# A change to a kernel

A Trainium2 kernel in Tile for eight cores. Each change is traced through the code before it is run; then its result is given, and at the end why.

## The inputs

From the reference program:

~~~python
kernel_name = 'mk_vit_tower_cls_d1_tok_img768_r4_fcd72c'
~~~

The reference program's inputs, by name, type and shape, before any split over the cores:

~~~text
x: bfloat16 [4, 3, 512, 192]
cls_tok: bfloat16 [1, 1, 192]
L0_tok_freq_bands: bfloat16 [6]
L0_tok_W: bfloat16 [192, 6912]
L0_attn_w_qkv: bfloat16 [192, 768]
L0_attn_temp: bfloat16 [12, 1]
L0_attn_w_out: bfloat16 [768, 192]
L0_attn_b_out: bfloat16 [192]
L0_ffn_gate_w: bfloat16 [8, 192]
L0_ffn_shared_gate: bfloat16 [2, 768, 192]
L0_ffn_shared_up: bfloat16 [2, 768, 192]
L0_ffn_shared_down: bfloat16 [2, 192, 768]
L0_ffn_routed_gate: bfloat16 [8, 768, 192]
L0_ffn_routed_up: bfloat16 [8, 768, 192]
L0_ffn_routed_down: bfloat16 [8, 192, 768]
~~~

## The kernel

This version passes the check below.

~~~python
import math
from contextlib import ExitStack
import ml_dtypes
import numpy as np
import concourse.bass as bass
from concourse import mybir
BF = mybir.dt.bfloat16
F32 = mybir.dt.float32
I32 = mybir.dt.int32
I16 = mybir.dt.int16
ACT = mybir.ActivationFunctionType
OP = mybir.AluOpType
AX = mybir.AxisListType
PSUM = bass.MemoryType.PSUM
GROUP = [list(range(8))]
NT = 257
CLS = 128
SLOTS = 120
NF = 6
W_PIECES = ((0,), (1,), (2,), (3,), (4, 5))
SIN_SCALE = float(np.nextafter(np.float32(2.0 * math.pi / 65536.0), np.float32(0.0)))
def input_shard_spec():
    r = ("core_a", "core_b", "hbm")
    return {
        "L0_tok_W": ("hbm", None),
        "L0_ffn_routed_gate": (r, None, None),
        "L0_ffn_routed_up": (r, None, None),
        "L0_ffn_routed_down": (r, None, None),
        "L0_ffn_shared_gate": ("core_a", ("core_b", "hbm"), None),
        "L0_ffn_shared_up": ("core_a", ("core_b", "hbm"), None),
        "L0_ffn_shared_down": (None, r, None),
    }
def _tables():
    bf = ml_dtypes.bfloat16
    core = np.zeros((8, 128, 90), np.float32)
    for r in range(8):
        core[r, :, 0] = 1.0 - (r % 2)
        core[r, :, 1 + (r & ~1)] = 1.0
        core[r, :, 1 + (r | 1)] = 1.0
        core[r, :, 9 + (r ^ 1)] = 1.0
        core[r, :, 17] = -30000.0 * (r % 2)
    cb = np.zeros((128, 801), np.float32)
    hs = np.zeros((12, 768), np.float32)
    cb[:, 0:128] = np.triu(np.ones((128, 128)), 1)
    cb[:, 128:256] = 1.0
    cb[:, 256:384] = np.arange(128)[None, :] + 1
    cb[:, 256 + SLOTS - 1] = -1.0
    cb[:, 384 + SLOTS - 1] = 1.0
    cb[:, 512:769] = np.arange(257)[None, :]
    rw = np.zeros((128, 2, 8, 2), np.float32)
    for t in range(2):
        rw[:, t, :, 0] = (np.arange(128) + 129 * t)[:, None]
    cb[:, 769:801] = rw.reshape(128, 32)
    for k in range(6):
        for p in range(128):
            head = (6 * p + k) // 64
            hs[head, k * 128 + p] = 1.0
            core[:, p, 18 + k * 12 + head] = 1.0
    return core, cb.astype(bf), np.eye(128).astype(bf), hs.astype(bf)
def kernel(tc, ins, outs):
    nc = tc.nc
    out = outs[0][:]
    ins = {k: v[:] for k, v in ins.items()}
    core_np, cb_np, id_np, hs_np = _tables()
    core_t = nc.inline_tensor(core_np, "core_tab")
    cb_t = nc.inline_tensor(cb_np, "const_bf")
    hs_t = nc.inline_tensor(hs_np, "const_hs")
    id_t = nc.inline_tensor(id_np, "const_id")
    pid = nc.sync.partition_id()
    me = nc.vector.partition_id()
    peer = nc.s_assert_within(
        nc.vector.snap(me + 1 - (me % 2) * 2), 0, 7, skip_runtime_bounds_check_because="r ^ 1 of a core index"
    )
    with (
        tc.sbuf_pool(name="keep", bufs=1) as kp,
        tc.sbuf_pool(name="work", bufs=2) as wk,
    ):
        early = ExitStack()
        ep_ = early.enter_context(tc.sbuf_pool(name="early", bufs=1))
        def T(shape, dt, name):
            return kp.tile(shape, dt, name=name)
        def E(shape, dt, name):
            return ep_.tile(shape, dt, name=name)
        keep = tc.keep_in_program_order
        keep(nc.scalar.preload_act_table_set("natural_log_exp_and_others"))
        cls = T([1, 192], BF, "cls")
        nc.scalar.dma_start(out=cls[:], in_=ins["cls_tok"].rearrange("a b d -> (a b) d"))
        idt = T([128, 128], BF, "idt")
        nc.scalar.dma_start(out=idt[:], in_=id_t[:])
        fr = T([128, NF], BF, "fr")
        nc.scalar.dma_start(out=fr[:], in_=ins["L0_tok_freq_bands"].unsqueeze(0).to_broadcast([128, NF]))
        xin = E([128, 2, 576], BF, "xin")
        xv = ins["x"].rearrange("b c n d -> (b c n d)").rearrange(
            "(r p t f) -> r p t f", r=8, p=128, t=2
        )
        for cols in (slice(0, 256), slice(256, 576)):
            nc.sync.dma_start(out=xin[:, :, cols], in_=xv[bass.ds(pid, 1), :, :, cols].rearrange("r p t f -> (r p) t f"))
        wn = E([96, 1536], BF, "wn")
        even = nc.s_assert_within(pid - pid % 2, 0, 6, skip_runtime_bounds_check_because="a core index less its low bit")
        nc.sync.dma_start(out=wn[:], in_=ins["L0_tok_W"][:, bass.ds(even * 768, 1536)])
        w4 = E([24, 768], BF, "w4")
        row4 = nc.s_assert_within(even * 12, 0, 72, skip_runtime_bounds_check_because="even is at most 6")
        nc.sync.dma_start(out=w4[:], in_=ins["L0_tok_W"][bass.ds(row4, 24), 6144:6912])
        sgn = E([96, 2, 192], BF, "sgn")
        sun = E([96, 2, 192], BF, "sun")
        sdn = E([24, 2, 768], BF, "sdn")
        nc.sync.dma_start(out=sgn[:], in_=ins["L0_ffn_shared_gate"][0].rearrange("(j p) h -> p j h", p=96))
        nc.sync.dma_start(out=sun[:], in_=ins["L0_ffn_shared_up"][0].rearrange("(j p) h -> p j h", p=96))
        nc.sync.dma_start(out=sdn[:], in_=ins["L0_ffn_shared_down"].rearrange("x h i -> h x i"))
        tabs = T([128, 90], F32, "tabs")
        nc.sync.dma_start(out=tabs[:], in_=core_t[:][bass.ds(pid, 1)].rearrange("r p f -> (r p) f"))
        loads_2, loads_3 = [], []
        def load(group, dst, src):
            group.append(nc.sync.dma_start(out=dst, in_=src))
        wqA = T([128, 768], BF, "wqA")
        wqB = T([128, 768], BF, "wqB")
        wq = ins["L0_attn_w_qkv"]
        cb = T([128, 801], BF, "cb")
        hst = T([12, 768], BF, "hst")
        ng = T([128, 6, 192], BF, "ng")
        nu = T([128, 6, 192], BF, "nu")
        nd = T([96, 2, 768], BF, "nd")
        bo = T([128, 192], BF, "bo")
        temp = T([128, 12], BF, "temp")
        gw = T([8, 192], BF, "gw")
        wo = T([128, 6, 192], BF, "wo")
        load(loads_2, wqA[:], wq[0:128, :])
        load(loads_2, wqB[0:64, :], wq[128:192, :])
        load(loads_2, wqB[64:128, :], wq[128:192, :])
        load(loads_2, temp[:], ins["L0_attn_temp"].rearrange("h o -> o h").to_broadcast([128, 12]))
        load(loads_2, hst[:], hs_t[:])
        load(loads_2, gw[:], ins["L0_ffn_gate_w"][:])
        load(loads_2, bo[:], ins["L0_attn_b_out"].unsqueeze(0).to_broadcast([128, 192]))
        load(loads_2, ng[:], ins["L0_ffn_routed_gate"][0].rearrange("(p a) h -> p a h", a=6))
        load(loads_2, nu[:], ins["L0_ffn_routed_up"][0].rearrange("(p a) h -> p a h", a=6))
        load(loads_3, cb[:], cb_t[:])
        load(loads_3, wo[:], ins["L0_attn_w_out"].rearrange("(p k) o -> p k o", k=6))
        load(loads_3, nd[:], ins["L0_ffn_routed_down"][0].rearrange("(a p) i -> p a i", p=96))
        ident = idt[:]
        tab = tabs[:, 0:18]
        hm = tabs[:, 18:90].rearrange("p (k h) -> p k h", k=6)
        tri = cb[:, 0:128]
        ones = cb[:, 128:256]
        iota1 = cb[:, 256 : 256 + SLOTS]
        last_slot = cb[0:1, 384:512]
        iotat = cb[:, 512:769]
        rw = cb[:, 769:801].rearrange("p (t e j) -> p t e j", t=2, e=8)
        hs = hst[:].rearrange("p (k h) -> p k h", k=6)
        wT = [T([128, 8, 216 * len(ks)], BF, f"wT{i}") for i, ks in enumerate(W_PIECES)]
        ssE = T([128, 8, 6], F32, "ssE")
        mtE = T([128, 8, 12], F32, "mtE")
        shw = [T([128, 8, n], BF, f"shw{i}") for i, n in enumerate((192, 192, 192, 288))]
        rgu = [T([128, 8, 768], BF, f"rgu{i}") for i in range(3)]
        rdn = T([128, 8, 1152], BF, "rdn")
        gat = T([128, 8, 384], BF, "gat")
        gcl = T([1, 8, 192], BF, "gcl")
        filler = T([128, 512], BF, "filler")
        nc.gpsimd.memset(filler[:], 0.0)
        def warm(ps, n):
            for _ in range(n):
                keep(nc.tensor.matmul(ps, filler[:, 0:128], filler[:], start=True, stop=True))
        eps = T([128, 1], F32, "eps")
        nc.vector.memset(eps[:], 1e-5)
        with tc.collective(
            replica_groups=GROUP,
            shared_outs=[w[:] for w in wT + shw + rgu] + [rdn[:], ssE[:], mtE[:], gat[:], gcl[:]],
            sems=16,
        ) as cc, ExitStack() as scopes:
            weights = scopes.enter_context(ExitStack())
            ps_w = weights.enter_context(tc.tile_pool(name="ps_w", bufs=2, space=PSUM))
            psum = weights.enter_context(ExitStack())
            ps_acc = psum.enter_context(tc.tile_pool(name="ps_acc", bufs=2, space=PSUM))
            ps_tr = psum.enter_context(tc.tile_pool(name="ps_tr", bufs=4, space=PSUM))
            def gather(dst, src, sem):
                return cc.remote_dma_broadcast_einops(
                    dst, src, remote_sem=cc.sems[sem], repeat="R p f -> S p R f"
                )
            def rstd_of(var_ap, dst, pin=lambda i: i):
                pin(nc.scalar.activation(dst, var_ap, ACT.Ln, bias=eps[0 : dst.shape[0], :]))
                pin(nc.scalar.activation(dst, dst, ACT.Exp, scale=-0.5))
            def stats(dst, src, pin=lambda i: i):
                st = wk.tile([128, 6], F32, name="bnst", bufs=4)
                np_ = src.shape[0]
                pin(nc.vector.bn_stats(st[0:np_, :], src))
                pin(nc.vector.bn_aggr(dst, st[0:np_, :]))
            def normed(dst, src, mv_, rs_):
                nc.vector.tensor_scalar(dst, src, mv_, rs_, OP.subtract, OP.mult)
            xnAB = T([128, 2, 258], BF, "xnAB")
            xnA, xnB = xnAB[:, 0, :], xnAB[:, 1, :]
            mvc = T([1, 2], F32, "mvc")
            rsc = T([1, 1], F32, "rsc")
            clsn = T([1, 192], BF, "clsn")
            stats(mvc[:], cls[:])
            rstd_of(mvc[:, 1:2], rsc[:])
            keep(nc.scalar.preload_act_table_set("trig_and_small"))
            nc.vector.tensor_scalar(clsn[:], cls[:], mvc[:, 0:1], rsc[:, 0:1], OP.subtract, OP.mult)
            fs = T([128, NF], F32, "fs")
            nc.vector.tensor_scalar(fs[:], fr[:], 65536.0, None, OP.mult)
            ph = T([128, 1], F32, "ph")
            nc.vector.memset(ph[0:64, :], 0.0)
            nc.vector.memset(ph[64:128, :], 16384.0)
            fts = [E([128, 2304], BF, f"ft{k}") for k in range(4)]
            fts += fts[0:2]
            angs = [E([128, 2304], I32, f"ang{k}") for k in range(2)] * 3
            def angle(k, a, b, eng=None, src=None):
                if src is None:
                    src = xT[:, a % 1024 : a % 1024 + b - a] if a < 2048 else xT[:, 1024:1280]
                add = 0.0 if a < 1024 else 16384.0 if a < 2048 else ph[:, 0:1]
                keep((eng or nc.vector).tensor_scalar(
                    angs[k][:, a:b], src, fs[:, k : k + 1], add, OP.mult, OP.add
                ))
            def sine(k, a, b):
                keep(nc.scalar.activation(
                    fts[k][:, a:b], angs[k][:, a:b].bitcast(I16)[:, ::2], ACT.Sin, scale=SIN_SCALE
                ))
            warm(ps_tr.tile([128, 1024], BF, name="tr")[:].bitcast(F32), 5)
            xT = E([128, 1280], BF, "xT")
            xps = []
            for c0, c1 in ((0, 2), (2, 4), (4, 5)):
                pt = ps_tr.tile([128, 1024], BF, name="tr")
                xps.append(pt)
                for c in range(c0, c1):
                    for t in range(2):
                        o = (c - c0) * 256 + t * 128
                        if c < 4:
                            nc.tensor.transpose(pt[:, o : o + 128], xin[:, t, c * 128 : c * 128 + 128], ident)
                        else:
                            nc.tensor.transpose(pt[0:64, o : o + 128], xin[:, t, 512:576], ident)
                            nc.tensor.transpose(pt[64:128, o : o + 128], xin[:, t, 512:576], ident)
            def x_copy(i, c0, c1):
                keep(nc.vector.tensor_copy(xT[:, c0 * 256 : c1 * 256], xps[i][:, 0 : (c1 - c0) * 256]))
            angle(0, 0, 256, src=xps[0][:, 0:256])
            sine(0, 0, 256)
            x_copy(0, 0, 2)
            angle(0, 256, 512)
            sine(0, 256, 512)
            angle(0, 1024, 1536, nc.gpsimd)
            wsend = [E([128, 216 * len(ks)], BF, f"wsend{i}") for i, ks in enumerate(W_PIECES)]
            wps = []
            def w_transpose(i):
                ks = W_PIECES[i]
                n = len(ks)
                pt = ps_tr.tile([128, 1024], BF, name="tr")
                wps.append(pt)
                for b, k in enumerate(ks):
                    for v in range(2):
                        f, j = 6 * v + k, (2 * b + v) * 96
                        nc.tensor.transpose(pt[:, j : j + 96], wn[:, f : f + 1525 : 12], ident[0:96, 0:96])
                for b, k in enumerate(ks):
                    for v in range(2):
                        f, j = 6 * v + k, 192 * n + b * 24
                        nc.tensor.transpose(
                            pt[64 * v : 64 * v + 64, j : j + 24], w4[:, f : f + 757 : 12], ident[0:24, 0:24]
                        )
            def w_send(i):
                sem = (0, 1, 2, 3, 14)[i]
                inc = gather(wT[i][:], wsend[i][:], sem)
                cc.wait_inc(cc.sems[sem], inc, acquire=[wT[i][:]])
            def w_copy(i):
                return keep(nc.vector.tensor_copy(wsend[i][:], wps[i][:, 0 : 216 * len(W_PIECES[i])]))
            hps = [ps_acc.tile([128, 512], F32, name="acc") for _ in range(2)]
            x_copy(1, 2, 4)
            angle(0, 1536, 2048, nc.gpsimd)
            w_transpose(0)
            keep(nc.scalar.copy(wsend[0][:], wps[0][:, 0:216]))
            w_send(0)
            warm(hps[0][:], 3)
            angle(0, 512, 1024)
            sine(0, 1024, 1536)
            sine(0, 512, 1024)
            x_copy(2, 4, 5)
            angle(0, 2048, 2304)
            sine(0, 1536, 2048)
            sine(0, 2048, 2304)
            w_transpose(1)
            w_copy(1)
            w_send(1)
            shp = ps_w.tile([128, 1024], BF, name="trw")
            for j in range(2):
                keep(nc.tensor.transpose(shp[:, j * 96 : j * 96 + 96], sgn[:, j, 0:128], ident[0:96, 0:96]))
                keep(nc.tensor.transpose(shp[:, 192 + j * 96 : 288 + j * 96], sun[:, j, 0:128], ident[0:96, 0:96]))
            for x in range(2):
                for a in range(6):
                    o = 576 + x * 144 + a * 24
                    keep(nc.tensor.transpose(shp[:, o : o + 24], sdn[:, x, a * 128 : a * 128 + 128], ident[0:24, 0:24]))
            for j in range(2):
                keep(nc.tensor.transpose(shp[0:64, 384 + j * 96 : 480 + j * 96], sgn[:, j, 128:192], ident[0:96, 0:96]))
                keep(nc.tensor.transpose(shp[64:128, 384 + j * 96 : 480 + j * 96], sun[:, j, 128:192], ident[0:96, 0:96]))
            angle(1, 0, 1024)
            sine(1, 0, 1024)
            angle(1, 1024, 2048, nc.gpsimd)
            angle(1, 2048, 2304)
            sine(1, 1024, 2304)
            def angles(k):
                angle(k, 0, 1024)
                if k < 4:
                    angle(k, 1024, 2048, nc.gpsimd)
                else:
                    angle(k, 1024, 2048)
                angle(k, 2048, 2304)
            for i in (2, 3, 4):
                w_transpose(i)
                sent = w_copy(i)
                if i < 4:
                    w_send(i)
                if i == 2:
                    angles(2)
            def behind(loads, ins_):
                for one in loads:
                    tc.add_manual_dep(
                        one.ins, ins_.ins.name,
                        mybir.DependencyInfo(mybir.DependencyClass.Sync, mybir.DependencyReason.DATA),
                        reason="keeps the DMA queues free for the exchanges",
                    )
            behind(loads_2, sent)
            shs = T([128, 864], BF, "shs")
            keep(nc.vector.tensor_copy(shs[:], shp[:, 0:864]))
            shared_inc = 0
            for k in range(NF):
                if k > 2:
                    angles(k)
                if k > 1:
                    cuts = {2: (0, 2304), 3: (0, 1024, 2304), 4: (0, 1024, 2304), 5: (0, 1024, 1792, 2304)}[k]
                    for a, b in zip(cuts, cuts[1:]):
                        sine(k, a, b)
                if k == 3:
                    w_send(4)
                for j in {3: (0, 1), 4: (2,), 5: (3,)}.get(k, ()):
                    shared_inc += gather(shw[j][:], shs[:, 192 * j : 192 * j + (288 if j == 3 else 192)], 13)
                i = min(k, 4)
                b, n = W_PIECES[i].index(k), len(W_PIECES[i])
                order = [(c, t) for c in range(9) for t in range(2)]
                if k == NF - 1:
                    order = [(c, t) for t, c0, c1 in ((0, 0, 4), (1, 0, 4), (0, 4, 7), (1, 4, 5), (0, 7, 9), (1, 5, 9)) for c in range(c0, c1)]
                for c, t in order:
                    if c < 8:
                        ch, j = c % 4, (2 * b + c // 4) * 96
                        rhs = wT[i][:, 2 * ch : 2 * ch + 2, j : j + 96]
                    else:
                        rhs = wT[i][:, :, 192 * n + b * 24 : 192 * n + b * 24 + 24].rearrange("p (q h) f -> p h q f", h=2)
                    nc.tensor.matmul(
                        hps[t][:, 0:192],
                        fts[k][:, c * 256 + t * 128 : c * 256 + t * 128 + 128],
                        rhs,
                        start=(k == 0 and c == 0),
                        stop=(k == NF - 1 and c == 8),
                    )
            cc.wait_inc(cc.sems[13], shared_inc, acquire=[w[:] for w in shw])
            rsnd = [T([128, 768], BF, f"rsnd{q}") for q in range(3)]
            dsnd = T([128, 1152], BF, "dsnd")
            def behind_transpose(dst, src, idn):
                keep(nc.tensor.transpose(dst, src, idn))
            raw = {}
            def routed_gate_up(q, pt=None):
                pt = raw[q] = ps_w.tile([128, 1024], BF, name="trw") if pt is None else pt
                for b in range(2):
                    a, o = 2 * q + b, 128 * b
                    behind_transpose(pt[:, o : o + 128], ng[:, a, 0:128], ident)
                    behind_transpose(pt[:, 256 + o : 384 + o], nu[:, a, 0:128], ident)
                for b in range(2):
                    a, o = 2 * q + b, 128 * b
                    behind_transpose(pt[0:64, 512 + o : 640 + o], ng[:, a, 128:192], ident)
                    behind_transpose(pt[64:128, 512 + o : 640 + o], nu[:, a, 128:192], ident)
            def routed_copy(copy, q):
                if q < 3:
                    keep(copy(rsnd[q][:], raw[q][:, 0:768]))
                else:
                    keep(copy(dsnd[:, 576 * (q - 3) : 576 * (q - 2)], raw[q][:, 0:576]))
            def routed_send(q):
                src, dst = (rsnd[q], rgu[q]) if q < 3 else (dsnd, rdn)
                sem = (4, 7, 8, 9)[q]
                inc = gather(dst[:], src[:], sem)
                cc.wait_inc(cc.sems[sem], inc, acquire=[dst[:]])
            def routed_down(hf):
                pt = raw[3 + hf] = ps_w.tile([128, 1024], BF, name="trw")
                for a in range(3):
                    for hh in range(2):
                        o = a * 192 + hh * 96
                        behind_transpose(pt[:, o : o + 96], nd[:, hh, 3 * hf + a : 768 : 6], ident[0:96, 0:96])
            keep(nc.scalar.preload_act_table_set("natural_log_exp_and_others"))
            h0 = T([128, 2, 192], F32, "h0")
            mv = T([128, 2, 2], F32, "mv")
            rs = T([128, 2], F32, "rs")
            xn = T([128, 2, 192], BF, "xn")
            for t in range(2):
                stats(mv[:, t, :], hps[t][:, 0:192], keep)
                rstd_of(mv[:, t, 1:2], rs[:, t : t + 1], keep)
            pc = ps_tr.tile([128, 1024], BF, name="tr")
            behind_transpose(pc[:, 0:1], clsn[:, 0:128], ident[0:1, 0:1])
            behind_transpose(pc[0:64, 2:3], clsn[:, 128:192], ident[0:1, 0:1])
            behind_transpose(pc[64:128, 2:3], clsn[:, 128:192], ident[0:1, 0:1])
            behind_transpose(pc[:, 4:12], gw[:, 0:128], ident[0:8, 0:8])
            behind_transpose(pc[0:64, 12:20], gw[:, 128:192], ident[0:8, 0:8])
            warm(ps_tr.tile([128, 1024], BF, name="tr")[:].bitcast(F32), 3)
            pN = [ps_tr.tile([128, 1024], BF, name="tr") for _ in range(2)]
            for t in range(2):
                last = keep(nc.vector.scalar_tensor_tensor(
                    xn[:, t, :], hps[t][:, 0:192], mv[:, t, 0:1], rs[:, t : t + 1].to_broadcast([128, 192]), OP.subtract, OP.mult
                ))
                if t == 0:
                    behind(loads_3, last)
            for t in range(2):
                keep(nc.scalar.copy(h0[:, t, :], hps[t][:, 0:192]))
            for t, half in ((0, 1), (0, 0), (1, 0), (1, 1)):
                if half == 0:
                    behind_transpose(pN[t][:, 0:128], xn[:, t, 0:128], ident)
                else:
                    behind_transpose(pN[t][0:64, 128:256], xn[:, t, 128:192], ident)
                    behind_transpose(pN[t][64:128, 128:256], xn[:, t, 128:192], ident)
            keep(nc.vector.tensor_scalar(xnA[:, CLS : CLS + 1], pc[:, 0:1], tab[:, 0:1], None, OP.mult))
            keep(nc.vector.tensor_scalar(xnB[:, CLS : CLS + 1], pc[:, 2:3], tab[:, 0:1], None, OP.mult))
            gA = T([128, 8], BF, "gA")
            gB = T([64, 8], BF, "gB")
            keep(nc.scalar.copy(gA[:], pc[:, 4:12]))
            keep(nc.scalar.copy(gB[:], pc[0:64, 12:20]))
            for t in range(2):
                first = 129 * t
                keep(nc.vector.tensor_copy(
                    xnAB[:, :, first : first + 128], pN[t][:, 0:256].rearrange("p (h c) -> p h c", h=2)
                ))
            selt = T([128, 6, 12], F32, "selt")
            keep(nc.vector.tensor_tensor(selt[:], hm, temp[:].unsqueeze(1).to_broadcast([128, 6, 12]), OP.mult))
            brow = T([1, NT], BF, "brow")
            one128 = T([1, 128], BF, "one128")
            nc.vector.memset(one128[:], 1.0)
            nc.vector.memset(brow[:], 0.0)
            keep(nc.vector.tensor_copy(brow[:, CLS : CLS + 1], tab[0:1, 17:18]))
            h0hi = T([128, 2, 192], BF, "h0hi")
            h0lo = T([128, 2, 192], BF, "h0lo")
            keep(nc.gpsimd.tensor_tensor(h0[:], h0[:], bo[:].unsqueeze(1).to_broadcast([128, 2, 192]), OP.add))
            keep(nc.gpsimd.tensor_copy(h0hi[:], h0[:]))
            keep(nc.gpsimd.tensor_tensor(h0lo[:], h0[:], h0hi[:], OP.subtract))
            psum.close()
            attn = weights.enter_context(ExitStack())
            ps_at = attn.enter_context(tc.tile_pool(name="ps_at", bufs=6, space=PSUM))
            def bank():
                return ps_at.tile([128, 512], F32, name="at")
            early.close()
            lp = scopes.enter_context(tc.sbuf_pool(name="late", bufs=1))
            def L(shape, dt, name):
                return lp.tile(shape, dt, name=name)
            wS = L([128, 6, NT], BF, "wS")
            w2 = L([128, 6, NT], BF, "w2")
            ss = T([128, 6], F32, "ss")
            wp = [bank() for _ in range(6)]
            for k in range(6):
                nc.tensor.matmul(wp[k][:, 0:NT], wqA[:, k:768:6], xnA[:, 0:NT], start=True, stop=False)
            for k in range(6):
                r = slice(64 * (k % 2), 64 * (k % 2) + 64)
                nc.tensor.matmul(wp[k][:, 0:NT], wqB[r, k:768:6], xnB[r, 0:NT], start=False, stop=True)
            routed_gate_up(0)
            routed_gate_up(1)
            for k in range(6):
                if k not in (1, 3):
                    squared = nc.scalar.activation(
                        w2[:, k, :], wp[k][:, 0:NT], ACT.Square, accum_out=ss[:, k : k + 1]
                    )
                else:
                    nc.vector.tensor_copy(wS[:, k, :], wp[k][:, 0:NT])
                    nc.vector.scalar_tensor_tensor(
                        w2[:, k, :], wS[:, k, :], 1.0, wS[:, k, :], OP.mult, OP.mult, accum_out=ss[:, k : k + 1]
                    )
            w2p = [bank()[:].bitcast(BF) for _ in range(2)]
            for k in (0, 1, 2, 3, 4, 5):
                for t, first in enumerate((0, CLS + 1)):
                    behind_transpose(w2p[t][:, k * 128 : k * 128 + 128], w2[:, k, first : first + 128], ident)
            w2T = L([128, 2, 768], BF, "w2T")
            routed_gate_up(2, bank()[:].bitcast(BF))
            inc = gather(ssE[:], ss[:], 5)
            cc.wait_inc(cc.sems[5], inc, acquire=[ssE[:]])
            for k in (0, 2, 4, 5):
                if k in (0, 4):
                    nc.vector.tensor_copy(wS[:, k, :], wp[k][:, 0:NT])
                else:
                    keep(nc.scalar.copy(wS[:, k, :], wp[k][:, 0:NT]))
            routed_copy(nc.scalar.copy, 0)
            routed_send(0)
            routed_copy(nc.scalar.copy, 1)
            routed_copy(nc.scalar.copy, 2)
            inv = T([128, 6], F32, "inv")
            nc.vector.tensor_tensor(inv[:].unsqueeze(1), ssE[:, bass.ds(peer, 1), :], ss[:].unsqueeze(1), OP.add)
            nc.vector.reciprocal(inv[:], inv[:])
            lw = T([128, 6, 12], BF, "lw")
            keep(nc.vector.scalar_tensor_tensor(
                lw[:], inv[:].unsqueeze(2).to_broadcast([128, 6, 12]), 1e24, selt[:], OP.min, OP.mult
            ))
            for t in range(2):
                keep(nc.vector.tensor_copy(w2T[:, t, :], w2p[t][:, 0:768]))
            lg = bank()
            keep(nc.tensor.matmul(lg[0:12, 0:NT], one128[:, 0:12], brow[:], start=True, stop=False))
            for k in range(6):
                keep(nc.tensor.matmul(lg[0:12, 0:NT], lw[:, k, :], w2[:, k, :], start=False, stop=(k == 5)))
            ee = T([12, NT + 130], BF, "ee")
            zz = T([12, 1], F32, "zz")
            keep(nc.vector.tensor_reduce(ee[:, NT : NT + 1], lg[0:12, 0:NT], AX.X, OP.max, negate=True))
            keep(nc.scalar.activation(ee[:, 0:NT], lg[0:12, 0:NT], ACT.Exp, bias=ee[:, NT : NT + 1], accum_out=zz[:]))
            routed_down(0)
            routed_copy(nc.vector.tensor_copy, 3)
            routed_down(1)
            keep(nc.vector.tensor_copy(ee[:, NT + 129 : NT + 130], zz[:]))
            eb = L([128, 6, NT], BF, "eb")
            mt = T([128, 12], F32, "mt")
            eTp = bank()
            warm(eTp[:], 2)
            eT = T([128, 2, 12], BF, "eT")
            for t, first in enumerate((0, CLS + 1)):
                behind_transpose(eTp[:].bitcast(BF)[:, 12 * t : 12 * t + 12], ee[:, first : first + 128], ident[0:12, 0:12])
            dz = bank()
            mzp = bank()
            for k in range(6):
                keep(nc.tensor.matmul(
                    mzp[:, 3 * k : 3 * k + 3], hs[:, k, :], ee[:, CLS : NT + 130 : 129], start=True, stop=True
                ))
            keep(nc.vector.tensor_copy(eT[:].rearrange("p t h -> p (t h)"), eTp[:].bitcast(BF)[:, 0:24]))
            def spread_weights(k):
                ep = bank()
                keep(nc.tensor.matmul(ep[:, 0:NT], hs[:, k, :], ee[:, 0:NT], start=True, stop=True))
                keep(nc.scalar.copy(eb[:, k, :], ep[:, 0:NT]))
            spread_weights(0)
            spread_weights(1)
            dots = T([128, 6, 12], F32, "dots")
            dd = T([128, 6], F32, "dd")
            for k in range(6):
                for t in range(2):
                    keep(nc.tensor.matmul(
                        dz[:, 12 * k : 12 * k + 12], w2T[:, t, k * 128 : k * 128 + 128], eT[:, t, :],
                        start=(t == 0), stop=(t == 1), skip_group_check=True,
                    ))
            mz = T([128, 6, 3], F32, "mz")
            cl = T([128, 6], F32, "cl")
            keep(nc.vector.tensor_copy(mz[:].rearrange("p k j -> p (k j)"), mzp[:, 0:18]))
            keep(nc.vector.tensor_tensor(cl[:], mz[:, :, 0], w2[:, :, CLS], OP.mult))
            keep(nc.vector.tensor_copy(mt[:, 0:6], mz[:, :, 1]))
            keep(nc.vector.scalar_tensor_tensor(cl[:], cl[:], 1.0 / (1.0 + 1e-8), mz[:, :, 2], OP.mult, OP.add))
            keep(nc.vector.tensor_tensor(dots[:], dz[:, 0:72].rearrange("p (k h) -> p k h", k=6), hm, OP.mult))
            keep(nc.vector.tensor_reduce(dd[:], dots[:], AX.X, OP.add))
            keep(nc.vector.scalar_tensor_tensor(mt[:, 6:12], dd[:], 1.0 / (1.0 + 1e-8), cl[:], OP.mult, OP.add))
            for k in range(2, 6):
                spread_weights(k)
            spare = ps_w.tile([128, 1024], BF, name="trw")[:].bitcast(F32)
            warm(spare, 4)
            inc = gather(mtE[:], mt[:], 6)
            cc.wait_inc(cc.sems[6], inc, acquire=[mtE[:]])
            routed_copy(nc.scalar.copy, 4)
            for q in (1, 2, 3):
                routed_send(q)
            we = L([128, 6, NT], BF, "we")
            for cs in (slice(0, 3), slice(3, 5), slice(5, 6)):
                keep(nc.vector.tensor_tensor(we[:, cs, :], wS[:, cs, :], eb[:, cs, :], OP.mult))
            op = [bank() for _ in range(3)]
            for t in range(3):
                parts = [(ident, part[:, t, :]) for part in (h0hi, h0lo)] if t < 2 else [(one128[:], x) for x in (cls[:], bo[0:1, :])]
                for i, (w, x) in enumerate(parts):
                    keep(nc.tensor.matmul(op[t][:, 0:192], w, x, start=(i == 0), stop=False))
            warm(spare, 2)
            cf = T([128, 6], F32, "cf")
            c1 = cf[:].unsqueeze(1)
            nc.vector.tensor_tensor(c1, mt[:, 0:6].unsqueeze(1), mtE[:, bass.ds(peer, 1), 0:6], OP.subtract)
            keep(nc.scalar.activation(cf[:], cf[:], ACT.Exp))
            nc.vector.tensor_tensor(c1, c1, mtE[:, bass.ds(peer, 1), 6:12], OP.mult)
            nc.vector.scalar_tensor_tensor(cf[:], cf[:], -1.0, mt[:, 6:12], OP.mult, OP.subtract)
            nc.vector.reciprocal(cf[:], cf[:])
            wos = T([128, 6, 192], BF, "wos")
            for k in range(6):
                if k % 3 == 2:
                    keep(nc.scalar.activation(wos[:, k, :], wo[:, k, :], ACT.Copy, scale=cf[:, k : k + 1]))
                else:
                    nc.vector.tensor_scalar(wos[:, k, :], wo[:, k, :], cf[:, k : k + 1], None, OP.mult)
            h1 = T([128, 3, 192], F32, "h1")
            mv2 = T([128, 3, 2], F32, "mv2")
            rs2 = T([128, 3], F32, "rs2")
            x2 = T([128, 3, 256], BF, "x2")
            FIRST = (0, 129, CLS)
            for t in range(3):
                for k in range(6):
                    keep(nc.tensor.matmul(
                        op[t][:, 0:192], we[:, k, FIRST[t] : FIRST[t] + 128], wos[:, k, :], start=False, stop=(k == 5)
                    ))
            pT = [bank()[:].bitcast(BF) for _ in range(2)]
            scratch = bank()
            warm(scratch[:], 4)
            for t in range(3):
                stats(mv2[:, t, :], op[t][:, 0:192], keep)
                rstd_of(mv2[:, t, 1:2], rs2[:, t : t + 1], keep)
            for t in range(3):
                keep(nc.vector.scalar_tensor_tensor(
                    x2[:, t, 0:192], op[t][:, 0:192], mv2[:, t, 0:1], rs2[:, t : t + 1].to_broadcast([128, 192]),
                    OP.subtract, OP.mult,
                ))
            xAB = T([128, 2, 258], BF, "xAB")
            xA, xB = xAB[:, 0, :], xAB[:, 1, :]
            for t in range(3):
                keep(nc.scalar.copy(h1[:, t, :], op[t][:, 0:192]))
                if t < 2:
                    keep(nc.scalar.copy(x2[:, t, 192:256], x2[:, t, 128:192]))
            keep(nc.scalar.preload_act_table_set("silu_and_others"))
            pC = scratch
            pCb = pC[:].bitcast(BF)
            def turned(pa, pb, o, t, m, halves):
                for half in halves:
                    if half == 0:
                        keep(nc.tensor.transpose(pa[:, o : o + m], x2[0:m, t, 0:128], ident[0:m, 0:m]))
                    else:
                        for r in (slice(0, 64), slice(64, 128)):
                            keep(nc.tensor.transpose(pb[r, o : o + m], x2[0:m, t, 128:192], ident[0:m, 0:m]))
            turned(pT[0], pT[0][:, 128:], 0, 0, 128, (1, 0))
            warm(pC[:], 1)
            turned(pT[1], pT[1][:, 128:], 0, 1, 128, (0, 1))
            turned(pCb, pCb[:, 2:], 0, 2, 1, (1, 0))
            for t in range(2):
                first = 129 * t
                keep(nc.vector.tensor_copy(
                    xAB[:, :, first : first + 128], pT[t][:, 0:256].rearrange("p (h c) -> p h c", h=2)
                ))
            keep(nc.vector.tensor_copy(xAB[:, :, CLS : CLS + 1], pCb[:, 0:4].rearrange("p (h c) -> p h c", h=2)[:, :, 0:1]))
            weights.close()
            ps_mm = scopes.enter_context(tc.tile_pool(name="ps_mm", bufs=8, space=PSUM))
            def bank():
                return ps_mm.tile([128, 512], F32, name="mm")
            turn = [0]
            steps = iter(())
            def gated(units, n, steps=steps, between=None):
                ps = [(bank(), bank()) for _ in units]
                turn[0] ^= 1
                for half in (0, 1) if turn[0] else (1, 0):
                    first = half != turn[0]
                    for (wg, wu, wb, parts, dst), (gp, up) in zip(units, ps):
                        for i, (cs, ra, rb, c) in enumerate(parts):
                            begin, end = first and i == 0, not first
                            if half == 0:
                                ws = (wg(c), wu(c))
                                xs = (ra, ra)
                            else:
                                ws = (wb(c)[0:64], wb(c)[64:128])
                                xs = (rb[0:64], rb[64:128])
                            for o, w, x in zip((gp, up), ws, xs):
                                keep(nc.tensor.matmul(o[:, cs], w, x, start=begin, stop=end, skip_group_check=True))
                if between:
                    between()
                for (wg, wu, wb, parts, dst), (gp, up) in zip(units, ps):
                    sg = wk.tile([128, 512], BF, name="sg", bufs=4)
                    nc.scalar.activation(sg[:, 0:n], gp[:, 0:n], ACT.Silu)
                    keep(nc.vector.tensor_tensor(dst, sg[:, 0:n], up[:, 0:n], OP.mult))
                    next(steps, None)
            sw = [w[:].rearrange("p r f -> p (r f)") for w in shw[0:3]]
            hS = L([128, 2, 6, NT], BF, "hS")
            def shared_units(x, a0, steps=steps, between=None):
                gated([(
                    lambda c: sw[0][:, c : c + 128], lambda c: sw[1][:, c : c + 128],
                    lambda c: sw[2][:, c : c + 128],
                    [(slice(0, NT), xA[:, 0:NT], xB[:, 0:NT], x * 768 + a * 128)], hS[:, x, a, :],
                ) for a in range(a0, a0 + 2)], NT, steps, between)
            rl = T([128, 3, 8], F32, "rl")
            srt = T([128, 3, 8], F32, "srt")
            rp = bank()
            for t in range(3):
                cs = slice(FIRST[t], FIRST[t] + 128)
                nc.tensor.matmul(rp[:, t * 8 : t * 8 + 8], xA[:, cs], gA[:], start=True, stop=False)
                nc.tensor.matmul(rp[:, t * 8 : t * 8 + 8], xB[0:64, cs], gB[:], start=False, stop=True)
            nc.vector.tensor_copy(rl[:].rearrange("p t e -> p (t e)"), rp[:, 0:24])
            for t in range(3):
                keep(nc.vector.max(srt[:, t, :], rl[:, t, :]))
            mask = T([128, 3, 8], BF, "mask")
            keep(nc.vector.tensor_tensor(mask[:], rl[:], srt[:, :, 1:2].to_broadcast([128, 3, 8]), OP.is_ge))
            gap = T([128, 3, 8], F32, "gap")
            keep(nc.vector.tensor_tensor(gap[:], srt[:, :, 0:1].to_broadcast([128, 3, 8]), rl[:], OP.subtract))
            pos = bank()
            pp1 = T([128, 2, 8], F32, "pp1")
            def positions():
                nc.tensor.matmul(pos[:, 0:8], tri, mask[:, 0, :], start=True, stop=True)
                nc.tensor.matmul(pos[:, 8:16], ones, mask[:, 0, :], start=True, stop=False)
                nc.tensor.matmul(pos[:, 8:16], tri, mask[:, 1, :], start=False, stop=True)
                nc.tensor.matmul(pos[:, 16:24], ones, mask[:, 0, :], start=True, stop=False)
                nc.tensor.matmul(pos[:, 16:24], ones, mask[:, 1, :], start=False, stop=True)
                keep(nc.vector.scalar_tensor_tensor(
                    pp1[:].rearrange("p t e -> p (t e)"), pos[:, 0:16], 1.0,
                    mask[:, 0:2, :].rearrange("p t e -> p (t e)"), OP.add, OP.mult,
                ))
            shared_units(0, 0, between=positions)
            most = T([128, 1], I32, "most")
            ex = T([128, 3, 8], F32, "ex")
            th = T([128, 3, 8], F32, "th")
            zr = T([128, 3], F32, "zr")
            dn = T([128, 3], F32, "dn")
            rwc = T([1, 8, 2], BF, "rwc")
            nc.vector.memset(rwc[:], float(CLS))
            def combine_weights():
                v = nc.vector
                keep(v.tensor_scalar(ex[:], th[:], 1.0, None, OP.add))
                yield
                keep(v.reciprocal(ex[:], ex[:]))
                yield
                keep(v.tensor_scalar(ex[:], ex[:], 2.0, -1.0, OP.mult, OP.add))
                yield
                keep(v.tensor_reduce(zr[:], ex[:], AX.X, OP.add))
                keep(v.tensor_tensor(ex[:], ex[:], mask[:], OP.mult))
                yield
                keep(v.tensor_reduce(dn[:], ex[:], AX.X, OP.add))
                yield
                keep(v.scalar_tensor_tensor(dn[:], zr[:], 1e-8, dn[:], OP.mult, OP.add))
                yield
                keep(v.reciprocal(dn[:], dn[:]))
                yield
                keep(v.tensor_tensor(ex[:], ex[:], dn[:].unsqueeze(2).to_broadcast([128, 3, 8]), OP.mult))
                yield
                keep(v.tensor_copy(rw[:, :, :, 1], ex[:, 0:2, :]))
                keep(v.tensor_copy(rwc[:, :, 1], ex[0:1, 2, :]))
            chain = combine_weights()
            S = L([128, 2, 8, 128], BF, "S")
            nc.gpsimd.memset(S[:, :, :, SLOTS:128], 0.0)
            disp = [L([128, 2, 4, SLOTS], BF, f"disp{i}") for i in range(2)]
            def one_hot(hf):
                for e in range(4 * hf, 4 * hf + 4):
                    for t in range(2):
                        eng = nc.gpsimd if e % 4 == 3 else nc.vector
                        keep(eng.tensor_scalar(S[:, t, e, 0:SLOTS], iota1, pp1[:, t, e : e + 1], None, OP.is_equal))
                        yield
            def dispatch(hf):
                for ab in range(2):
                    dp = bank()
                    for t in range(2):
                        nc.tensor.matmul(
                            dp[:, 0 : 4 * SLOTS].rearrange("p (e c) -> p e c", e=4), x2[:, t, 0:128] if ab == 0 else x2[:, t, 128:256],
                            S[:, t, 4 * hf : 4 * hf + 4, 0:SLOTS],
                            start=(t == 0), stop=(t == 1),
                        )
                    dst = disp[hf][:, ab, :, 0 : SLOTS - 1]
                    srcv = dp[:, 0 : 4 * SLOTS].rearrange("p (e c) -> p e c", e=4)[:, :, 0 : SLOTS - 1]
                    nc.scalar.copy(dst, srcv)
                for ab, src in ((0, xA), (1, xB)):
                    nc.vector.tensor_copy(
                        disp[hf][:, ab, :, SLOTS - 1 : SLOTS], src[:, CLS : CLS + 1].unsqueeze(1).to_broadcast([128, 4, 1])
                    )
            nc.scalar.activation(th[:], gap[:], ACT.Tanh, scale=0.5)
            for _ in one_hot(0):
                pass
            keep(nc.vector.tensor_reduce(most[:], pos[:, 16:24], AX.X, OP.max))
            shared_units(0, 2)
            shared_units(0, 4)
            dispatch(0)
            for _ in one_hot(1):
                pass
            shared_units(1, 0)
            shared_units(1, 2, chain)
            dispatch(1)
            shared_units(1, 4, chain)
            h2 = T([128, 3, 192], F32, "h2")
            def shared_down(t):
                sp = bank()
                for x in range(2):
                    for a in range(6):
                        keep(nc.tensor.matmul(
                            sp[:, 0:192], hS[:, x, a, FIRST[t] : FIRST[t] + 128],
                            shw[3][:, :, x * 144 + a * 24 : x * 144 + a * 24 + 24],
                            start=(x == 0 and a == 0), stop=(x == 1 and a == 5),
                        ))
                keep(nc.vector.scalar_tensor_tensor(h2[:, t, :], sp[:, 0:192], 0.5, h1[:, t, :], OP.mult, OP.add))
            shared_down(0)
            shared_down(1)
            swT = L([SLOTS, 8, NT], BF, "swT")
            tw = T([SLOTS, 8, 2], F32, "tw")
            def slot_weights():
                twp = bank()
                keep(nc.tensor.matmul(
                    twp[:, 0:16], last_slot, rwc[:].rearrange("p e j -> p (e j)"), start=True, stop=False, skip_group_check=True
                ))
                for e in range(8):
                    for t in range(2):
                        keep(nc.tensor.matmul(
                            twp[:, 2 * e : 2 * e + 2], S[:, t, e, :], rw[:, t, e, :], start=False, stop=(t == 1),
                            skip_group_check=True,
                        ))
                keep(nc.vector.tensor_copy(tw[:].rearrange("p e j -> p (e j)"), twp[0:SLOTS, 0:16]))
            def slots_to_tokens():
                for e in range(8):
                    keep(nc.vector.tensor_scalar(
                        swT[:, e, :], iotat[0:SLOTS, :], tw[:, e, 0:1], tw[:, e, 1:2], OP.is_equal, OP.mult
                    ))
                    yield
            back = slots_to_tokens()
            hR = L([128, 6, 8, SLOTS], BF, "hR")
            for a in range(6):
                if a == 2:
                    for _ in chain:
                        pass
                q, o = a // 2, 128 * (a % 2)
                units = []
                for hf in range(2):
                    parts = [
                        (slice(j * SLOTS, j * SLOTS + SLOTS), disp[hf][:, 0, j, :], disp[hf][:, 1, j, :], 4 * hf + j)
                        for j in range(4)
                    ]
                    units.append((
                        lambda e, q=q, o=o: rgu[q][:, e, o : o + 128],
                        lambda e, q=q, o=o: rgu[q][:, e, 256 + o : 384 + o],
                        lambda e, q=q, o=o: rgu[q][:, e, 512 + o : 640 + o],
                        parts, hR[:, a, 4 * hf : 4 * hf + 4, :].rearrange("p e c -> p (e c)"),
                    ))
                if a < 2:
                    gated(units, 4 * SLOTS, chain)
                elif a == 2:
                    gated(units, 4 * SLOTS)
                elif a == 3:
                    gated(units, 4 * SLOTS, back, between=slot_weights)
                elif a < 5:
                    gated(units, 4 * SLOTS, back)
                else:
                    for unit in units:
                        gated([unit], 4 * SLOTS)
            shared_down(2)
            yS = L([SLOTS, 8, 192], BF, "yS")
            fin = [bank() for _ in range(2)]
            fc = bank()
            def combine(e):
                for t in range(2):
                    keep(nc.tensor.matmul(
                        fin[t][:, 0:192], swT[:, e, FIRST[t] : FIRST[t] + 128], yS[:, e, :], start=(e == 0), stop=(e == 7)
                    ))
            def combine_cls(e):
                keep(nc.tensor.matmul(
                    fc[:, 0:192], swT[:, e, CLS : CLS + 128], yS[:, e, :], start=(e == 0), stop=(e == 7)
                ))
            for e in range(8):
                yp = bank()
                for a in range(6):
                    keep(nc.tensor.matmul(
                        yp[0:SLOTS, 0:192], hR[:, a, e, :], rdn[:, e, a * 192 : a * 192 + 192], start=(a == 0), stop=(a == 5)
                    ))
                if e % 2:
                    keep(nc.scalar.copy(yS[:, e, :], yp[0:SLOTS, 0:192]))
                else:
                    keep(nc.vector.tensor_copy(yS[:, e, :], yp[0:SLOTS, 0:192]))
                    next(back, None)
                    next(back, None)
                if e:
                    combine(e - 1)
            for e in range(3):
                combine_cls(e)
            combine(7)
            for e in range(3, 8):
                combine_cls(e)
            ob = T([128, 2, 192], BF, "ob")
            oc = T([1, 192], BF, "oc")
            dense = [bank() for _ in range(4)]
            branching = (mybir.EngineType.PE, mybir.EngineType.Activation, mybir.EngineType.DVE)
            def count_of(ap):
                return nc.values_load(
                    ap, engines=branching, min_val=0, max_val=256,
                    skip_runtime_bounds_check_because="a count of at most 256 tokens",
                )
            crowd = count_of(most[0:1, 0:1])
            with tc.If(crowd > SLOTS - 1, preferred_fallthrough_block=False) as crowded:
                for t in range(2):
                    nc.vector.tensor_tensor(h2[:, t, :], h2[:, t, :], fin[t][:, 0:192], OP.add)
                wov = T([128, 2, 8], F32, "wov")
                nc.vector.scalar_tensor_tensor(wov[:], pp1[:], SLOTS - 0.5, ex[:, 0:2, :], OP.is_gt, OP.mult)
                hD = hS[:, 0, :, :]
                counts = T([128, 8], I32, "counts")
                for t in range(2):
                    nc.tensor.matmul(dense[0][:, 0:8], ones, mask[:, t, :], start=(t == 0), stop=(t == 1))
                nc.vector.tensor_copy(counts[:], dense[0][:, 0:8])
                def dense_expert(e):
                    for a in range(6):
                        q, o = a // 2, 128 * (a % 2)
                        for h in range(2):
                            g = dense[h][:, 0:NT]
                            nc.tensor.matmul(
                                g, rgu[q][:, e, 256 * h + o : 256 * h + o + 128], xA[:, 0:NT], start=True, stop=False
                            )
                            r = slice(64 * h, 64 * h + 64)
                            nc.tensor.matmul(g, rgu[q][r, e, 512 + o : 640 + o], xB[r, 0:NT], start=False, stop=True)
                        nc.scalar.activation(hS[:, 1, a, :], dense[0][:, 0:NT], ACT.Silu)
                        nc.vector.tensor_tensor(hD[:, a, :], hS[:, 1, a, :], dense[1][:, 0:NT], OP.mult)
                    for t in range(2):
                        y = dense[2 + t][:, 0:192]
                        for a in range(6):
                            nc.tensor.matmul(
                                y, hD[:, a, FIRST[t] : FIRST[t] + 128], rdn[:, e, a * 192 : a * 192 + 192],
                                start=(a == 0), stop=(a == 5),
                            )
                        nc.vector.scalar_tensor_tensor(
                            h2[:, t, :], y, wov[:, t, e : e + 1], h2[:, t, :], OP.mult, OP.add
                        )
                for e in range(8):
                    with tc.If(count_of(counts[0:1, e : e + 1]) > SLOTS - 1):
                        dense_expert(e)
                nc.vector.tensor_copy(ob[:], h2[:, 0:2, :])
                nc.vector.tensor_tensor(oc[:], h2[0:1, 2, :], fc[0:1, 0:192], OP.add)
            with crowded.Else():
                for t in range(2):
                    nc.vector.tensor_tensor(ob[:, t, :], h2[:, t, :], fin[t][:, 0:192], OP.add)
                nc.vector.tensor_tensor(oc[:], h2[0:1, 2, :], fc[0:1, 0:192], OP.add)
            pieces = [slice(a, b) for a, b in ((0, 32), (32, 80), (80, 128))]
            for rows, sem in zip(pieces, (10, 11, 15)):
                inc = gather(gat[rows], ob[rows].rearrange("p t d -> p (t d)"), sem)
                cc.wait_inc(cc.sems[sem], inc, acquire=[gat[rows]])
            inc = gather(gcl[:], oc[:], 12)
            cc.wait_inc(cc.sems[12], inc, acquire=[gcl[:]])
        tokens = out[:, 1:513, :].rearrange("b (s p t) d -> s p b (t d)", s=2, p=128)
        for rows in pieces:
            for sd, eng in ((0, nc.sync), (1, nc.scalar)):
                eng.dma_start(out=tokens[sd, rows], in_=gat[rows, sd:8:2, :])
        nc.sync.dma_start(out=out[:, 0, :].unsqueeze(0), in_=gcl[:, 0:8:2, :])
~~~

## The check

Each version is built for the chip and then run in the instruction-level simulator with its race detector on. The run must end, and the outputs must be finite and agree with the reference within bounds. A version can fail by a data race, a semaphore race, a deadlock, NaN or inf, wrong values, a read of memory that it has not written, or a refusal by the build. The simulator fills memory that was never written with NaN and refuses most reads of bytes that still belong to an earlier tile. Tile gives a tile its slot at its first write; tiles of one tag take their slots in the order in which the code first writes them, while other ready work may be reordered; a deadlock over slots is found when the kernel is built.

## Change 1, to the kernel above

~~~diff
--- before.py
+++ after.py
@@ -451,15 +451,14 @@
             routed_gate_up(0)
             routed_gate_up(1)
             for k in range(6):
-                if k not in (1, 3):
+                if k not in (1, 3, 5):
                     squared = nc.scalar.activation(
                         w2[:, k, :], wp[k][:, 0:NT], ACT.Square, accum_out=ss[:, k : k + 1]
                     )
                 else:
-                    nc.vector.tensor_copy(wS[:, k, :], wp[k][:, 0:NT])
-                    nc.vector.scalar_tensor_tensor(
-                        w2[:, k, :], wS[:, k, :], 1.0, wS[:, k, :], OP.mult, OP.mult, accum_out=ss[:, k : k + 1]
-                    )
+                    keep(nc.vector.scalar_tensor_tensor(
+                        w2[:, k, :], wp[k][:, 0:NT], 1.0, wp[k][:, 0:NT], OP.mult, OP.mult, accum_out=ss[:, k : k + 1]
+                    ))
             w2p = [bank()[:].bitcast(BF) for _ in range(2)]
             for k in (0, 1, 2, 3, 4, 5):
                 for t, first in enumerate((0, CLS + 1)):
@@ -468,13 +467,13 @@
             routed_gate_up(2, bank()[:].bitcast(BF))
             inc = gather(ssE[:], ss[:], 5)
             cc.wait_inc(cc.sems[5], inc, acquire=[ssE[:]])
-            for k in (0, 2, 4, 5):
-                if k in (0, 4):
-                    nc.vector.tensor_copy(wS[:, k, :], wp[k][:, 0:NT])
+            for k in (1, 2, 3, 5, 0, 4):
+                if k not in (2, 5):
+                    keep(nc.vector.tensor_copy(wS[:, k, :], wp[k][:, 0:NT]))
                 else:
                     keep(nc.scalar.copy(wS[:, k, :], wp[k][:, 0:NT]))
             routed_copy(nc.scalar.copy, 0)
-            routed_send(0)
+            first_inc = gather(rgu[0][:, :, 0:512], rsnd[0][:, 0:512], 4)
             routed_copy(nc.scalar.copy, 1)
             routed_copy(nc.scalar.copy, 2)
             inv = T([128, 6], F32, "inv")
@@ -518,8 +517,7 @@
                 keep(nc.scalar.copy(eb[:, k, :], ep[:, 0:NT]))
             spread_weights(0)
             spread_weights(1)
-            dots = T([128, 6, 12], F32, "dots")
-            dd = T([128, 6], F32, "dd")
+            dots = T([128, 6, 13], F32, "dots")
             for k in range(6):
                 for t in range(2):
                     keep(nc.tensor.matmul(
@@ -531,10 +529,11 @@
             keep(nc.vector.tensor_copy(mz[:].rearrange("p k j -> p (k j)"), mzp[:, 0:18]))
             keep(nc.vector.tensor_tensor(cl[:], mz[:, :, 0], w2[:, :, CLS], OP.mult))
             keep(nc.vector.tensor_copy(mt[:, 0:6], mz[:, :, 1]))
-            keep(nc.vector.scalar_tensor_tensor(cl[:], cl[:], 1.0 / (1.0 + 1e-8), mz[:, :, 2], OP.mult, OP.add))
-            keep(nc.vector.tensor_tensor(dots[:], dz[:, 0:72].rearrange("p (k h) -> p k h", k=6), hm, OP.mult))
-            keep(nc.vector.tensor_reduce(dd[:], dots[:], AX.X, OP.add))
-            keep(nc.vector.scalar_tensor_tensor(mt[:, 6:12], dd[:], 1.0 / (1.0 + 1e-8), cl[:], OP.mult, OP.add))
+            keep(nc.vector.scalar_tensor_tensor(dots[:, :, 12], cl[:], 1.0 / (1.0 + 1e-8), mz[:, :, 2], OP.mult, OP.add))
+            keep(nc.vector.scalar_tensor_tensor(
+                dots[:, :, 0:12], dz[:, 0:72].rearrange("p (k h) -> p k h", k=6), 1.0 / (1.0 + 1e-8), hm, OP.mult, OP.mult
+            ))
+            keep(nc.vector.tensor_reduce(mt[:, 6:12], dots[:], AX.X, OP.add))
             for k in range(2, 6):
                 spread_weights(k)
             spare = ps_w.tile([128, 1024], BF, name="trw")[:].bitcast(F32)
@@ -542,6 +541,8 @@
             inc = gather(mtE[:], mt[:], 6)
             cc.wait_inc(cc.sems[6], inc, acquire=[mtE[:]])
             routed_copy(nc.scalar.copy, 4)
+            first_inc += gather(rgu[0][:, :, 512:768], rsnd[0][:, 512:768], 4)
+            cc.wait_inc(cc.sems[4], first_inc, acquire=[rgu[0][:]])
             for q in (1, 2, 3):
                 routed_send(q)
             we = L([128, 6, NT], BF, "we")
~~~

### Trace

1. Hunks in order.
 - Hunk 1: the squares of `wp[k]` for k = 1, 3, 5 go to VectorE straight from PSUM, with both tensor operands `wp[k][:, 0:NT]`. It touches `w2`, `ss` and banks of tag "at". The early `wS` copies for 1 and 3 go.
 - Hunk 2: the `wS` copies run in the order 1, 2, 3, 5, 0, 4, all kept, with 2 and 5 on ScalarE. `routed_send(0)` becomes a gather of columns 0:512 of `rsnd[0]` on semaphore 4, without a wait.
 - Hunk 3: `dots` grows to [128, 6, 13] and `dd` goes.
 - Hunk 4: `dots[:, :, 12]` takes the class term, the scale is folded into the products, and one reduce writes `mt[:, 6:12]`.
 - Hunk 5: the second gather, columns 512:768, and the single wait on semaphore 4.

2. Hunk 1, operands. `wp = [bank() for _ in range(6)]`, and `bank()` is a tile of `ps_at`, opened with `space=PSUM`. The new line is `nc.vector.scalar_tensor_tensor(w2[:, k, :], wp[k][:, 0:NT], 1.0, wp[k][:, 0:NT], OP.mult, OP.mult, ...)`. Its first and second tensor inputs are therefore both in PSUM. The 1.0 is an immediate, so neither tensor is a pointer scalar. Is that legal? The Trainium skill's PSUM page states that a VectorE instruction may take at most one tensor input from PSUM, and that a second one is read as zeros without an error on the chip. The exempt cases are pointer scalars and the match-value pairs; this instruction is neither. The removed code read `wS` twice, which is SBUF, after one copy from PSUM.

3. What follows by hand. For k = 1, 3 and 5 on every core the operand rule is broken, with no branch around it. If the build checks operands, the kernel is refused at the k = 1 trip. If the simulator follows the chip, `w2[:, 1, :]` is wp * 1.0 * 0 = 0 and `ss[:, 1]` = 0. The peer's sum is also 0, so `inv` is a reciprocal of 0, clipped by `OP.min` with 1e24. On the chip `lw` is then large and finite, and lw * w2 = 0. Half of the logit terms vanish there, which gives finite wrong values. If neither models the rule, the squares are right. The skill does not say which of these the build does.

4. Output side of the same line. `w2` is bf16 in SBUF, and `ss` is the float32 accumulator that the old line wrote too. All six columns of `ss` are written: 0, 2, 4 by ScalarE and 1, 3, 5 by VectorE. Nothing there is unwritten.

5. Slots of tag "at". `ps_at` has bufs=6 and `wp` fills all six. In the old code wp[1] and wp[3] had their last readers before the `w2p` transposes. Now every `wp` has a reader in the later copy loop, so the first write of `w2p[0]` needs a slot whose release is coded after it. Does this close a cycle? On VectorE the queue is stt 1, 3, 5, then copies 1, 3, 0, 4. On ScalarE it is squares 0, 2, 4, then copies 2, 5, then `routed_copy(nc.scalar.copy, 0)`. None of these reads `w2p`; `routed_copy(.., 0)` reads raw[0], whose transposes stand on PE before those of `w2p`. PE waits for squares and copies that wait for the `wp` matmuls, which are earlier on PE. So with `keep` ordering each engine alone there is no cycle.

6. Is `keep` per engine? If it ordered kept instructions across engines, the kept transposes into `w2p` would precede the kept copies that free their slots, and the build would deadlock. The old code had a third bank, `routed_gate_up(2, bank()[:].bitcast(BF))`, freed by the unkept copy of wp[0], so it does not settle the matter. The definition of `keep_in_program_order` is not printed. This stays a possibility, not a finding.

7. `wS` coverage. The loop (1, 2, 3, 5, 0, 4) writes all six indices. The first reader is `we` at `wS[:, cs, :]`, after the loop. Covered.

8. Bank conflicts. ScalarE squares wp[0], 2, 4 while VectorE reads 1, 3, 5, so the banks differ. wp[2] is both squared and copied by ScalarE. wp[5] is read by VectorE and then copied by ScalarE; wp[0] and wp[4] go from ScalarE to VectorE. Tile tracks same-bank pairs of engines within a tensor and puts them in order.

9. Semaphore 4. Two gathers now feed it: `first_inc = gather(rgu[0][:, :, 0:512], rsnd[0][:, 0:512], 4)`, then `first_inc += gather(..., 512:768 ...)`. One wait follows for the sum, acquiring all of `rgu[0]`. Could a partial count pass? There is no intermediate wait, and the total needs both increments from all senders. Semaphores 7, 8 and 9 serve q = 1, 2, 3 in `for q in (1, 2, 3)`, so 4 is not reused. The first expert reader, `rgu[q][:, e, o : o + 128]`, stands after the wait. Semaphore 13 is summed by the same kind of arithmetic through `shared_inc`.

10. Shapes of the split. 0:512 and 512:768 are 512 and 256 columns, together 768. Destination [128, 8, 512] against source [128, 512] fits "R p f -> S p R f". `rsnd[0]` is fully written by `routed_copy(.., 0)`, which copies 0:768 before the first gather.

11. `dots`. Column 12 is written by the class-term instruction with shape [128, 6], and columns 0:12 by the `dz` product with `hm` [128, 6, 12]. That instruction has one PSUM input, `dz`, while `hm` lives in `tabs`. The reduce reads 13 columns, all written, into `mt[:, 6:12]` [128, 6] in float32. The algebra is sum(dz * hm) * c + cl * c + mz2, the old value up to rounding. `cl` is written by the product line before its read. `dd` has no reader left.

12. Space. `dots` grows by 24 bytes per partition and `dd` frees 24, so there is no pressure.

13. Weighing. The exchange split and the reduce fold hold. The slot order of step 5 holds unless `keep` spans engines. The fault met on every schedule is the double PSUM operand on VectorE, which breaks a stated operand rule. The forecast is a refusal when the instruction is built; wrong values come next should the build let it through, and a slot deadlock is a smaller possibility.

Verdict before the run: the build refuses it (chance of passing: 27 in 100).

### Result

The version was refused by the build.

~~~text
   AssertionError: scalar_tensor_tensor: in0 and in1 cannot both be in PSUM; an instruction reads at most one non-scalar input from PSUM (copy one to SBUF first)
~~~

## Trying a fix

Step 2 found this fault: in0 and in1 of the message are the two `wp[k][:, 0:NT]` operands for k = 1, 3 and 5. An SBUF copy must precede each square, so `wS` is written first and the later loop copies only 2, 0 and 4.

~~~diff
--- before.py
+++ after.py
@@ -457,6 +457,7 @@
                     )
                 else:
+                    keep(nc.vector.tensor_copy(wS[:, k, :], wp[k][:, 0:NT]))
                     keep(nc.vector.scalar_tensor_tensor(
-                        w2[:, k, :], wp[k][:, 0:NT], 1.0, wp[k][:, 0:NT], OP.mult, OP.mult, accum_out=ss[:, k : k + 1]
+                        w2[:, k, :], wS[:, k, :], 1.0, wS[:, k, :], OP.mult, OP.mult, accum_out=ss[:, k : k + 1]
                     ))
             w2p = [bank()[:].bitcast(BF) for _ in range(2)]
@@ -468,5 +469,5 @@
             inc = gather(ssE[:], ss[:], 5)
             cc.wait_inc(cc.sems[5], inc, acquire=[ssE[:]])
-            for k in (1, 2, 3, 5, 0, 4):
+            for k in (2, 0, 4):
                 if k not in (2, 5):
                     keep(nc.vector.tensor_copy(wS[:, k, :], wp[k][:, 0:NT]))
~~~

Both tensor inputs of the square now lie in SBUF, and the two loops together still write all six `wS` slices. The last readers of wp[1], wp[3] and wp[5] stand before the three new "at" banks, so those slots need no later copy. What remains is risk that the refusal hid: the strided gathers into `rgu[0]` with one summed wait on semaphore 4, and the 13-column reduce. Both read as sound, so a pass is likely. Chance of passing: 85 in 100.

The patched version passed the check.

The run confirms the patched version as a whole; it was not run on a chip. The patch cures the fault for the check and keeps the third VectorE square, the split exchange and the 13-column `dots`. It gives up squaring straight from PSUM and the later `wS` copies for k = 1, 3 and 5. Reading `wp[k]` in one operand and `wS` in the other would also meet the limit. No hunk was tested alone.

## Why change 1 failed

The deciding rule stands in the message, and the Trainium skill's PSUM page states the same limit: at most one tensor input of a VectorE instruction may come from PSUM. Sharing one address makes no exception. Before the change, `nc.vector.tensor_copy(wS[:, k, :], wp[k][:, 0:NT])` protected the squares for k = 1 and 3, and `ACT.Square` on ScalarE, which has one tensor input, protected k = 5.

On a chip. The build refuses this version, so no program exists and nothing reaches a chip.

The trace in hindsight. Step 2 decided it. Step 13 puts the refusal first, and the result bears it out, including that the builder checks this rule, which step 3 had left open. Step 6 rested on the unprinted definition of `keep_in_program_order`. The build stopped at the operand check, so the slot-order doubt for `w2p` was never settled: the patched version copies wp[1], wp[3] and wp[5] before the `w2p` transposes and no longer has that order. The split of semaphore 4 and the 13-column `dots`, which steps 9 to 11 accept, stand unchanged in the patched version, and it passed with both.

To carry over. When a change makes a VectorE instruction read PSUM, whether by dropping a copy to SBUF or by moving work from ScalarE, count its tensor inputs in PSUM. At most one is allowed, pointer scalars and the match-value pairs apart, and squaring a tile by passing it twice counts as two.
